# A change to a kernel

A Trainium2 kernel in raw Bass. Each change is traced through the code before it is run; then its result is given, and at the end why.

## The inputs

From the reference program:

~~~python
kernel_name = 'mk_cond_resid_d4_seqx_r2_3679d4'
~~~

The reference program's inputs, by name, type and shape:

~~~text
x: float32 [2, 2048, 512]
condB_zX: float32 [2]
condB_zY: float32 [2]
condB_zR: float32 [2]
itok_B_0_3: int32 [2]
itok_B_0_30: int32 [2]
itok_B_0_2: int32 [2]
L1_cond_lora_A: float32 [4, 16, 512]
L1_cond_lora_B: float32 [4, 512, 16]
L1_cond_lang_embed: float32 [4, 512]
L2_cond_W: float32 [32, 512, 512]
L2_cond_b: float32 [32, 512]
L3_cond_W1: float32 [512, 128]
L3_cond_b1: float32 [128]
L3_cond_v: float32 [128]
~~~

## The kernel

This version passes the check below. Parts that the changes do not touch are left out, as marked.

~~~python
from contextlib import ExitStack
import numpy as np
import concourse.bass as bass
from concourse import mybir
F32 = mybir.dt.float32
F32R = mybir.dt.float32r
I32 = mybir.dt.int32
ALU = mybir.AluOpType
ACT = mybir.ActivationFunctionType
AX_X = mybir.AxisListType.X
P = 128
NEG = -1.0e30
def fused_layers(nc, x, z_x, z_y, z_r, lang_ids, cat_ids, prompt_ids, lora_a, lora_b, lang_embed,
                 cat_w, cat_b, w1, b1, v, out):
    BATCH, S, D = x.shape
    RANK = lora_a.shape[1]
    ATT = w1.shape[1]
    KC = D // P
    T = 4
    ROWS = P * T
    GROUPS = S // ROWS
    NG = BATCH * GROUPS
    NBLK = S // P
    NHALF = T // 2
    assert (KC, NBLK, RANK, ATT) == (4, 16, 16, P) and T == KC
    with ExitStack() as ctx:
        def sb(name, shape, dt=F32):
            return ctx.enter_context(nc.sbuf_tensor(name, shape, dt))
        def sem(name):
            return ctx.enter_context(nc.semaphore(name))
# ... lines 31 to 72 left out
        def sb_at(name, shape, dt=F32):
            where = at[0]
            t = nc.alloc_sbuf_tensor_at(name, shape, dt, offset=where)
            at[0] += (int(np.prod(shape[1:])) * 4 + 63) // 64 * 64
            return t, where
        def over(name, shape, dt, where, end):
            assert where + int(np.prod(shape[1:])) * 4 <= end
            return nc.alloc_sbuf_tensor_at(name, shape, dt, offset=where)
        (y0, y_at), (y1, _) = [sb_at(f"y{i}", [P, T + 2, D + 2]) for i in range(2)]
        y = [y0, y1]
        quad = [sb_at(f"quad{i}", [P, NHALF, D])[0] for i in range(2)]
        lap, _ = sb_at("lap", [P, NHALF, D])
        (x1a, x1_at), (x1b, _) = [sb_at(f"x1_{i}", [P, NHALF, D]) for i in range(2)]
        x1 = [x1a, x1b]
        (xh0, xt0_at), (xl0, _) = sb_at("xt_hi0", [P, KC, ROWS], F32R), sb_at("xt_lo0", [P, KC, ROWS], F32R)
        (xh1, xt1_at), (xl1, _) = sb_at("xt_hi1", [P, KC, ROWS], F32R), sb_at("xt_lo1", [P, KC, ROWS], F32R)
# ... lines 89 to 97 left out
        a_st, _ = sb_at("a_st", [P, D], F32R)
        b_st, _ = sb_at("b_st", [P, D], F32R)
        g_end = at[0]
        w1_sb, _ = sb_at("w1_sb", [P, KC, ATT])
        c_st = [sb_at(f"c_st{b}", [64, D], F32R)[0] for b in range(BATCH)]
        ct, _ = sb_at("ct", [P, KC])
        pbias, _ = sb_at("pbias", [P, BATCH])
        h_t, _ = sb_at("h_t", [P, ROWS])
# ... lines 106 to 138 left out
        us1 = over("us1", [P, NBLK, P], F32R, g_at[1] + 8 * row, g_end)
        ph, pl, us = [ph0, ph1], [pl0, pl1], [us0, us1]
        banks = [ctx.enter_context(nc.psum_tensor(f"bank{i}", [P, 512], F32)) for i in range(8)]
        main_ps, pre_ps, tr_ps, sc_ps, misc = banks[0:3], banks[3], banks[4:6], banks[6], banks[7]
        z_ps = tr_ps[0]
        out_ps = main_ps + [sc_ps]
        sum_ps = pre_ps
        def piece_bank(b, i):
            if b:
                return misc
            return [misc, main_ps[1], main_ps[2], sc_ps][i % 4] if i < 6 else [misc, sc_ps][i % 2]
        idx_loaded = sem("idx_loaded")
        zs_loaded = sem("zs_loaded")
        vec_loaded = sem("vec_loaded")
        small_loaded = sem("small_loaded")
        w_loaded = [sem(f"w_loaded{b}") for b in range(BATCH)]
        y_loaded = [sem(f"y_loaded{i}") for i in range(2)]
        out_stored = [sem(f"out_stored{i}") for i in range(4)]
        pool_step = sem("pool_step")
# ... lines 158 to 172 left out
        lo_made = sem("lo_made")
        pre_made = sem("pre_made")
        tanh_made = sem("tanh_made")
# ... lines 176 to 189 left out
        arg_made = sem("arg_made")
# ... lines 191 to 208 left out
        N_VEC = BATCH + 2
        N_WLOAD = 7
        PIECES = 13
        BY_ACT = (6, 7, 8, 9, 10, 12)
        def count_of(mine, upto):
            return sum(1 for m in range(upto + 1) if mine(m))
        def read_by_act(k):
            return k % PIECES in BY_ACT
        def wait_piece_read(eng, k):
            if read_by_act(k):
                eng.wait_ge(piece_act, count_of(read_by_act, k))
            else:
                eng.wait_ge(piece_dve, count_of(lambda m: not read_by_act(m), k))
        def wait_x3(eng, blk):
            eng.wait_ge(x3_made, blk + 1)
        def low_by_pool(blk):
            return blk in POOL_LOWS
        def wait_low(eng, blk):
            if low_by_pool(blk):
                eng.wait_ge(xl_pool, count_of(low_by_pool, blk))
            else:
                eng.wait_ge(xl_dve, count_of(lambda m: not low_by_pool(m), blk))
        def shared_end(blk):
            return blk in SHARED_ENDS
        def wait_bank_taken(eng, blk):
            if shared_end(blk):
                eng.wait_ge(out_act, count_of(shared_end, blk))
            else:
                eng.wait_ge(out_dve, count_of(lambda m: not shared_end(m), blk))
        def wait_out(eng, blk):
            if shared_end(blk):
                eng.wait_ge(out_pool, count_of(shared_end, blk))
            else:
                eng.wait_ge(out_dve, count_of(lambda m: not shared_end(m), blk))
        def y_loads(n):
            g = n % GROUPS
            return (3 if g == 0 else 1) + (3 if g == GROUPS - 1 else 1) + 1
        def y_count(n):
            return 16 * sum(y_loads(m) for m in range(n % 2, n + 1, 2))
        def wait_low_buffer(eng, blk):
            b, q = divmod(blk, NBLK)
            if b:
                eng.wait_ge(pooled, NBLK * (b - 1) + q + 1)
            elif q < 4:
                eng.wait_ge(transposed, KC * NG)
            elif q < 12:
                eng.wait_ge(main_made, T * (NG - 1))
            else:
                eng.wait_ge(main_made, T * NG)
        def low_part(eng, blk):
            q = blk % NBLK
            wait_low_buffer(eng, blk)
            eng.wait_ge(xh_made, blk + 1)
            return eng.tensor_tensor(xl[q], x3[:, blk, :], xh[:, q, :].bitcast(F32), ALU.subtract)
        def turn_at(n):
            return {2: (0, 1), 3: (2, 3)} if n == 0 else {0: (0, 1), 1: (2, 3)}
        def max_bank(b, j):
            return misc if b == 0 else [misc, tr_ps[1]][j % 2]
        block = ctx.enter_context(nc.Block())
        @block.sync
        def _(sp):
            def load_group(n):
                b, g = divmod(n, GROUPS)
                r0 = g * ROWS
                t, s = y[n % 2], y_loaded[n % 2]
                if n >= 2:
                    sp.wait_ge(l0_step, 10 * (n - 1))
# ... lines 276 to 301 left out
            def load_weights(b):
                cat = sp.value_load(idx[0:1, b:b + 1], min_val=0, max_val=cat_w.shape[0] - 1)
                lang = sp.value_load(idx[0:1, BATCH + b:BATCH + b + 1], min_val=0, max_val=lora_a.shape[0] - 1)
                if b:
                    wait_piece_read(sp, PIECES * (b - 1) + 9)
                    sp.wait_ge(g_split, (KC + 1) * b)
                sp.dma_start(wg, cat_w[bass.ds(cat, 1)].rearrange("a (c p) o -> p (a c) o", p=P)
# ... lines 309 to 318 left out
            def load_embed(b):
                lang = sp.value_load(idx[0:1, BATCH + b:BATCH + b + 1], min_val=0, max_val=lora_a.shape[0] - 1)
                sp.dma_start(vec_rows[b * KC:(b + 1) * KC, :],
                             lang_embed[bass.ds(lang, 1)].rearrange("a (c p) -> (a c) p", p=P)
                             ).then_inc(vec_loaded, 16)
# ... lines 324 to 330 left out
            sp.dma_start(pid_i[:], prompt_ids.rearrange("(a n) -> a n", a=1).to_broadcast([P, BATCH])
                         ).then_inc(small_loaded, 16)
            sp.dma_start(w1_sb[:], w1.rearrange("(c p) a -> p c a", p=P)).then_inc(small_loaded, 16)
            for n in range(1, 4):
                load_group(n)
# ... lines 336 to 339 left out
        def _(pool):
            steps = [0]
            def step(ins):
                steps[0] += 1
                ins.then_inc(pool_step, 1)
            def link(ins):
                step(ins)
                pool.wait_ge(pool_step, steps[0])
# ... lines 348 to 362 left out
            def pads(n):
                pool.wait_ge(y_loaded[n % 2], y_count(n))
                pool.tensor_copy(y[n % 2][:, 1:T + 1, 0:D + 2:D + 1],
                                 y[n % 2][:, 1:T + 1, 2:D:D - 3]).then_inc(pads_made, 1)
# ... lines 367 to 383 left out
            link(pool.tensor_copy(row_nof[:], row_no[:]))
            pool.wait_ge(small_loaded, 32)
            link(pool.tensor_copy(pidf[:], pid_i[:]))
            link(pool.tensor_scalar(kind[:, 0, :], pidf[:], 0.0, None, ALU.is_equal))
# ... lines 388 to 414 left out
            def weights_of_sums(b):
                pool.wait_ge(e_split, b + 1)
                if b:
                    pool.wait_ge(sums_made, b)
                for i in range(4):
                    pool.tensor_copy(ew[:, 32 * i::P + 1], e_hi[:].bitcast(F32)).then_inc(ew_made, 1)
                    pool.tensor_copy(ew[:, 32 * i + NBLK::P + 1], e_lo[:].bitcast(F32)).then_inc(ew_made, 1)
            def end_block(blk):
                if shared_end(blk):
                    pool.wait_ge(out_act, count_of(shared_end, blk))
                    pool.tensor_tensor(ot[blk % 4], ot[blk % 4], x3[:, blk, :], ALU.add).then_inc(out_pool, 1)
# ... lines 426 to 437 left out
        def _(act):
# ... lines 439 to 441 left out
            for i, src in enumerate((b1, v)):
                act.dma_start(vec_rows[BATCH * KC + i:BATCH * KC + i + 1, :], src.rearrange("(a n) -> a n", a=1)
                              ).then_inc(vec_loaded, 16)
            def make_quad(n, h):
                b = n // GROUPS
                if n == 0 and h == 0:
                    act.wait_ge(coef_made, 1)
                act.wait_ge(pads_made, n + 1)
                if n:
                    act.wait_ge(l0_step, 10 * (n - 1) + 5 * (h + 1))
                act.activation(quad[h][:], y[n % 2][:, 1 + NHALF * h:1 + NHALF * (h + 1), 1:D + 1],
                               ACT.Identity, bias=coef[:, 1, b:b + 1], scale=coef[:, 0, b:b + 1]
                               ).then_inc(quad_made, 1)
            def split_hi(n, c):
                act.wait_ge(transposed, KC * n + c + 1)
                if n >= 2:
                    act.wait_ge(main_made, T * (n - 1))
                act.activation(xt_hi[n % 2][:, c, :], tr_ps[c % 2][:], ACT.Copy).then_inc(hi_made, 1)
            def build_cols(b):
                act.wait_ge(w_loaded[b], 16 * N_WLOAD)
                for i in range(4):
                    act.activation(l1w[b][:, :, 32 * i:32 * i + RANK], b_raw[b], ACT.Copy).then_inc(lhs_cols, 1)
                act.wait_ge(vec_made, 1)
                for i in range(2):
                    act.activation(l1w[b][:, :, 32 * i + RANK:32 * i + RANK + 1],
                                   vec[:, KC * b:KC * (b + 1)].rearrange("p (c o) -> p c o", o=1), ACT.Copy
                                   ).then_inc(lhs_cols, 1)
                if b:
                    act.wait_ge(piece_made, PIECES * (b - 1) + 6)
                act.activation(a_st[:], a_raw[b], ACT.Copy).then_inc(lhs_cols, 1)
            def piece(b, i):
                src = piece_bank(b, i)
                k = PIECES * b + i
                if i == 0:
                    act.wait_ge(piece_made, k + 1)
                    if b:
                        act.wait_ge(piece_made, PIECES * (b - 1) + 6)
                    act.activation(b_st[:], src[:], ACT.Copy).then_inc(piece_hi, 1)
                elif i == 1:
                    wait_piece_read(act, k)
                    act.activation(c_st[b][:], cbias[b][0:64, :], ACT.Copy).then_inc(piece_hi, 1)
                elif i < 6:
                    wait_piece_read(act, k)
                    act.activation(g_hi[b][:, i - 2, :], wg[:, i - 2, :], ACT.Copy).then_inc(piece_hi, 1)
                elif i < 10:
                    act.wait_ge(piece_made, k + 1)
                    if b and i == 6:
                        act.wait_ge(piece_made, PIECES * (b - 1) + 12)
                    act.activation(gt[:, i - 6, :], src[:], ACT.Copy).then_inc(piece_act, 1)
                elif i == 10:
                    act.wait_ge(piece_made, k + 1)
                    act.activation(ct[:], src[:, 0:KC], ACT.Copy).then_inc(piece_act, 1)
                elif i == 11:
                    act.wait_ge(piece_made, k + 1)
                    act.activation(gw_hi[b][:].rearrange("p c a -> p (c a)"), src[:], ACT.Copy).then_inc(piece_hi, 1)
                else:
                    act.wait_ge(piece_made, k + 1)
                    act.activation(pbias[:, b:b + 1], src[:, 0:1], ACT.Identity,
                                   bias=vec[:, BATCH * KC:BATCH * KC + 1]).then_inc(piece_act, 1)
            def tanh(n):
                b = n // GROUPS
                act.wait_ge(pre_made, n + 1)
                if n % GROUPS == 0:
                    wait_piece_read(act, PIECES * (b + 1) - 1)
                if n:
                    act.wait_ge(score_made, n)
                act.activation(h_t[:], pre_ps[:], ACT.Tanh, bias=pbias[:, b:b + 1]).then_inc(tanh_made, 1)
            def take_block(blk):
                act.wait_ge(main_made, blk + 1)
                if blk == 15:
                    wait_piece_read(act, 2 * PIECES - 3)
                if blk == 16:
                    wait_piece_read(act, 2 * PIECES - 1)
                    act.wait_ge(masks_made, 1)
                act.activation(x3[:, blk, :], main_ps[blk % 3][:], ACT.Copy).then_inc(x3_made, 1)
            def high_part(blk):
                q = blk % NBLK
                if blk == 0:
                    act.wait_ge(l0_step, 10 * NG)
                if blk >= NBLK:
                    act.wait_ge(pooled, blk - NBLK + 1)
                wait_x3(act, blk)
                act.activation(xh[:, q, :], x3[:, blk, :], ACT.Copy).then_inc(xh_made, 1)
            def soft_exp(b):
                act.wait_ge(soft_dve, 3 * b + 3)
                act.activation(e_f[:], esub[:], ACT.Exp).then_inc(e_made, 1)
            def zb_parts(b):
                act.wait_ge(soft_pe, 3 * b + 3)
                act.activation(zb[:, b, :], misc[:, 0:2], ACT.Copy).then_inc(zb_hi, 1)
            def chunk_exp(b, j):
                act.wait_ge(arg_made, 4 * b + j + 1)
                for i in (1, 0):
                    t = pu[:, j % 2, i, :, :]
                    act.activation(t, t, ACT.Exp).then_inc(exp_made, 1)
                if b and j == 0:
                    act.wait_ge(main_made, T * NG)
                c = slice(4 * j, 4 * j + 4)
                act.wait_ge(exp_made, 8 * b + 2 * j + 1)
                act.activation(us[b][:, c, :], pu[:, j % 2, 1, :, :], ACT.Copy).then_inc(wt_hi, 1)
                act.wait_ge(exp_made, 8 * b + 2 * j + 2)
                act.activation(ph[b][:, c, :], pu[:, j % 2, 0, :, :], ACT.Copy).then_inc(wt_hi, 1)
            def sums_hi(b):
                act.wait_ge(sums_made, b + 1)
                if b:
                    act.wait_ge(pooled, NBLK * b)
                act.activation(cs[:], sum_ps[:], ACT.Copy).then_inc(cs_hi, 1)
            def end_block(blk):
                if not shared_end(blk):
                    return
                b, q = divmod(blk, NBLK)
                act.wait_ge(pooled, blk + 1)
                act.wait_ge(rz_made, blk // 4 + 1)
                if blk >= 4:
                    act.wait_ge(out_stored[blk % 4], 16 * (blk // 4))
                act.activation(ot[blk % 4], out_ps[blk % 4][:], ACT.Copy, scale=rz[:, b, q:q + 1]
                               ).then_inc(out_act, 1)
            make_quad(0, 0)
            make_quad(0, 1)
            build_cols(0)
            make_quad(1, 0)
            piece(0, 0)
            for c in range(KC):
                split_hi(0, c)
            make_quad(1, 1)
            for i in range(1, 6):
                piece(0, i)
            for n in range(NG):
                for k in range(T):
                    if n == 0:
                        for i in LEAD_PIECES[k]:
                            piece(0, i)
                    if n + 1 < NG and k in turn_at(n):
                        for c in turn_at(n)[k]:
                            split_hi(n + 1, c)
                    if k == 0 and 1 <= n < NG - 2:
                        make_quad(n + 2, 1)
                    if k == 0 and n:
                        tanh(n)
                    if 1 <= n < 4:
                        for i in NEXT_PIECES[n - 1][k]:
                            piece(1, i)
                    if n == 5 and k == 1:
                        soft_exp(0)
                    if n == 6 and k == 0:
                        zb_parts(0)
                    take_block(T * n + k)
                    if n == 0 and k in (2, 3):
                        make_quad(2, k - 2)
                    if k == T - 1 and 1 <= n < NG - 3:
                        make_quad(n + 3, 0)
                    if n >= NG - 2:
                        for q in range(2):
                            high_part(2 * (T * (n - NG + 2) + k) + q)
                    if (n, k) in EXP_AT:
                        chunk_exp(0, EXP_AT[(n, k)])
                if n == 0:
                    tanh(0)
                    build_cols(1)
                    make_quad(3, 0)
            sums_hi(0)
            soft_exp(1)
            for q in range(NBLK):
                end_block(q)
                if q == 2:
                    zb_parts(1)
                if q >= 1:
                    high_part(NBLK + q - 1)
                if q in (7, 11, 15):
                    chunk_exp(1, q // 4 - 1)
            high_part(2 * NBLK - 1)
            chunk_exp(1, 3)
            sums_hi(1)
            for q in range(NBLK, 2 * NBLK):
                end_block(q)
        @block.tensor
        def _(pe):
            def piece(b, i):
                k = PIECES * b + i
                o = piece_bank(b, i)
                if b == 0:
                    if i >= 4:
                        wait_piece_read(pe, i - (4 if i < 6 else 2))
                    if i:
                        wait_piece_read(pe, {1: 0, 2: 0, 3: 0, 4: 0, 5: 0, 6: 5, 7: 5, 8: 5, 9: 5,
                                             10: 1, 11: 9, 12: 10}[i])
                else:
                    wait_piece_read(pe, k - 1)
                if i == 0:
                    pe.wait_ge(lhs_cols, 7 * (b + 1))
                    pe.wait_ge(lhs_built, b + 1)
                    for c in range(KC):
                        m = pe.matmul(o[:], l1w[b][:, c, :], wg[:, c, :], start=(c == 0), stop=(c == KC - 1))
                elif i == 1:
                    m = pe.matmul(o[:], sel[:, 0, :], b_st[:], start=True, stop=True)
                elif i < 6:
                    c = i - 2
                    m = pe.matmul(o[:], a_st[:, c * P:(c + 1) * P], b_st[:], start=True, stop=True)
                elif i < 10:
                    mc = i - 6
                    for c in range(KC):
                        m = pe.transpose(o[:, c * P:(c + 1) * P], wg[:, c, mc * P:(mc + 1) * P], ident[:])
                elif i == 10:
                    for c in range(KC):
                        m = pe.matmul(o[:, c:c + 1], cbias[b][0:1, c * P:(c + 1) * P], ones[0:1, 0:1],
                                      start=True, stop=True)
                elif i == 11:
                    for c in range(KC):
                        for mc in range(KC):
                            m = pe.matmul(o[:, c * P:(c + 1) * P], gt[:, mc, c * P:(c + 1) * P],
                                          w1_sb[:, mc, :], start=(mc == 0), stop=(mc == KC - 1))
                else:
                    for mc in range(KC):
                        m = pe.matmul(o[:, 0:1], w1_sb[:, mc, :], ct[:, mc:mc + 1],
                                      start=(mc == 0), stop=(mc == KC - 1))
                m.then_inc(piece_made, 1)
            def turn_chunk(n, c):
                if c == 0:
                    pe.wait_ge(l0_step, 10 * (n + 1))
                k = KC * n + c
                if k >= 2:
                    pe.wait_ge(lo_made, k - 1)
                rows = tr_ps[c % 2][:].rearrange("d (p t) -> d t p", t=T)
                for t in range(T):
                    m = pe.transpose(rows[:, t, :], x1[t // NHALF][:, t % NHALF, c * P:(c + 1) * P], ident[:])
                m.then_inc(transposed, 1)
            def three(out, hi, lo, r_hi, r_lo, first, last):
                pe.matmul(out, hi, r_hi, start=first, stop=False)
                pe.matmul(out, hi, r_lo, start=False, stop=False)
                return pe.matmul(out, lo, r_hi, start=False, stop=last)
            def pre_group(n):
                b, i = n // GROUPS, n % 2
                if n % GROUPS == 0:
                    wait_piece_read(pe, PIECES * b + 11)
                    wait_piece_read(pe, PIECES * b + 12)
                pe.wait_ge(lo_made, KC * (n + 1))
                if n:
                    pe.wait_ge(tanh_made, n)
                for c in range(KC):
                    m = three(pre_ps[:], gw_hi[b][:, c, :], gw_lo[b][:, c, :], xt_hi[i][:, c, :], xt_lo[i][:, c, :],
                              c == 0, c == KC - 1)
                m.then_inc(pre_made, 1)
            def main_block(n, k):
                b, i, blk = n // GROUPS, n % 2, T * n + k
                if k == 0:
                    pe.wait_ge(lo_made, KC * (n + 1))
                    if n % GROUPS == 0:
                        pe.wait_ge(g_split, (KC + 1) * (b + 1) if n else 1)
                if blk >= 3:
                    wait_x3(pe, blk - 3)
# ... lines 691 to 698 left out
            def score_rows(n, half):
                pe.wait_ge(tanh_made, n + 1)
                if n == GROUPS:
                    pe.wait_ge(soft_dve, 1)
                for k in (2 * half, 2 * half + 1):
                    m = pe.matmul(sc_ps[:, T * n + k:T * n + k + 1], h_t[:, k * P:(k + 1) * P],
                                  vec[:, BATCH * KC + 1:BATCH * KC + 2], start=True, stop=True)
                if half:
                    m.then_inc(score_made, 1)
            def soft_turn(b):
                pe.wait_ge(soft_dve, 3 * b + 1)
                if b:
                    pe.wait_ge(arg_made, 4 * b)
                pe.transpose(misc[0:NBLK, 0:P], sc[:, b, :], ident[:]).then_inc(soft_pe, 1)
            def soft_spread(b):
                pe.wait_ge(soft_dve, 3 * b + 2)
                pe.matmul(misc[:, 0:NBLK], ones[0:NBLK, :], diagb[:], start=True, stop=True)
                pe.matmul(misc[:, NBLK:2 * NBLK], rep[:], xb16[:], start=True, stop=True).then_inc(soft_pe, 1)
            def soft_zb(b):
                pe.wait_ge(e_spread, b + 1)
                pe.wait_ge(soft_dve, 3 * b + 3)
                pe.matmul(misc[:, 0:2], e_quad[:], ones[:, 0:2], start=True, stop=True).then_inc(soft_pe, 1)
            def chunk_max(b, j):
                if j == 0:
                    pe.wait_ge(soft_dve, 3 * b + 3)
                    pe.wait_ge(zb_made, b + 1)
                if j > b:
                    pe.wait_ge(arg_made, 4 * b + j - b)
                for k in range(4):
                    q = 4 * j + k
                    m = pe.matmul(max_bank(b, j)[:, k * P:(k + 1) * P],
                                  pick[:, q:q + 1].to_broadcast([32 + NBLK, P]), nm_st[:], start=True, stop=True)
                m.then_inc(nm_made, 1)
            def chunk_sum(b, j):
                k = 4 * b + j
                pe.wait_ge(wt_lo, 2 * (k + 1))
                if j == 0:
# ... lines 736 to 744 left out
            def sums(b, q):
                if q == 0:
                    pe.wait_ge(ew_made, 8 * (b + 1))
                    if b == 0:
                        pe.wait_ge(tanh_made, NG)
                    else:
                        pe.wait_ge(cs_made, b)
                wait_low(pe, NBLK * b + q)
                lhs = ew[:, q * P:(q + 1) * P]
                pe.matmul(sum_ps[:], lhs, xh[:, q, :], start=(q == 0), stop=False)
                m = pe.matmul(sum_ps[:], lhs, xl[q], start=False, stop=(q == NBLK - 1))
                if q == NBLK - 1:
                    m.then_inc(sums_made, 1)
            def pool_own(b, q):
                blk = NBLK * b + q
                if blk < 3:
                    wait_x3(pe, BATCH * NBLK - 3 + (blk + 1) % 3)
                elif blk == 3:
                    pe.wait_ge(soft_dve, 4)
                else:
                    wait_bank_taken(pe, blk - 4)
                o = out_ps[blk % 4][:]
                pe.matmul(o, ph[b][:, q, :], xh[:, q, :], start=True, stop=False)
                pe.matmul(o, ph[b][:, q, :], xl[q], start=False, stop=False)
                pe.matmul(o, pl[b][:, q, :], xh[:, q, :], start=False, stop=False)
            def pool_others(b, q):
                if q == 0:
                    pe.wait_ge(cs_made, b + 1)
                pe.matmul(out_ps[(NBLK * b + q) % 4][:], us[b][:, q, :], cs[:], start=False, stop=True
                          ).then_inc(pooled, 1)
# ... lines 775 to 788 left out
            pe.wait_ge(vec_loaded, 16 * N_VEC)
            pe.transpose(tr_ps[0][:, 0:BATCH * KC + 2], vec_rows, ident[0:BATCH * KC + 2, 0:BATCH * KC + 2]
                         ).then_inc(vec_rows_turned, 1)
            pe.wait_ge(vec_made, 1)
            piece(0, 0)
            for c in range(KC):
                turn_chunk(0, c)
            for i in range(1, 6):
                piece(0, i)
            pe.wait_ge(small_loaded, 32)
            for n in range(NG):
                if n:
                    pre_group(n)
                for k in range(T):
                    main_block(n, k)
                    if n == 0:
                        for i in LEAD_PIECES[k]:
                            piece(0, i)
                    if n + 1 < NG and k in turn_at(n):
                        for c in turn_at(n)[k]:
                            turn_chunk(n + 1, c)
                    if 1 <= n < 4:
                        for i in NEXT_PIECES[n - 1][k]:
                            piece(1, i)
                    if n == 1 and k == 0:
                        for half in range(2):
                            score_rows(0, half)
                    if n and k in (1, 2):
                        score_rows(n, k - 1)
                    if (n, k) == (4, 0):
                        soft_turn(0)
                    if (n, k) == (4, 2):
                        soft_spread(0)
                    if (n, k) == (5, 3):
                        soft_zb(0)
                    if (n, k) in MAX_AT:
                        chunk_max(0, MAX_AT[(n, k)])
                if n == 0:
                    pre_group(0)
            for q in range(NBLK):
                sums(0, q)
                if q == 1:
                    soft_turn(1)
                if q == 8:
                    soft_spread(1)
            def between(q):
                if q == 3:
                    soft_zb(1)
                if q in (5, 9, 13):
                    chunk_max(1, q // 4 - 1)
            pool_blocks(0, between)
            for q in range(NBLK):
                sums(1, q)
# ... lines 842 to 845 left out
        def _(dve):
            chain = [0]
            def link(ins):
                chain[0] += 1
                ins.then_inc(dve_step, 1)
                dve.wait_ge(dve_step, chain[0])
            def build_lhs(b):
                dve.wait_ge(w_loaded[b], 16 * N_WLOAD)
                for c in range(KC):
                    d = wg[:, c, c * P:(c + 1) * P]
                    dve.tensor_tensor(d, d, ident[:], ALU.add).then_inc(dve_step, 1)
                chain[0] += KC
                dve.wait_ge(lhs_cols, 7 * (b + 1))
                dve.tensor_tensor(a_st[64:P, :], a_raw[b][64:P, :], a_st[64:P, :].bitcast(F32), ALU.subtract
                                  ).then_inc(lhs_built, 1)
            def piece(b, i):
                k = PIECES * b + i
                src = piece_bank(b, i)
                if read_by_act(k):
                    return
                dve.wait_ge(piece_made, k + 1)
                if i == 0:
                    dve.wait_ge(piece_hi, 7 * b + 1)
                    for s in (32, 96):
                        m = dve.tensor_tensor(b_st[s:s + 32, :], src[s:s + 32, :], b_st[s:s + 32, :].bitcast(F32),
                                              ALU.subtract)
                elif i == 1:
                    m = dve.tensor_tensor(cbias[b], src[:], b_bc[b], ALU.add)
                elif i < 6:
                    m = dve.tensor_tensor(wg[:, i - 2, :], src[:], wg[:, i - 2, :], ALU.add)
                elif i == 11:
                    dve.wait_ge(piece_hi, 7 * b + 7)
                    m = dve.tensor_tensor(gw_lo[b][:].rearrange("p c a -> p (c a)"), src[:],
                                          gw_hi[b][:].rearrange("p c a -> p (c a)").bitcast(F32), ALU.subtract)
                m.then_inc(piece_dve, 1)
            def piece_low(b, i):
                dve.wait_ge(piece_hi, 7 * b + i + 1)
                if i == 1:
                    dve.tensor_tensor(c_st[b][32:64, :], cbias[b][32:64, :], c_st[b][32:64, :].bitcast(F32),
                                      ALU.subtract).then_inc(g_split, 1)
                else:
                    dve.tensor_tensor(g_lo[b][:, i - 2, :], wg[:, i - 2, :], g_hi[b][:, i - 2, :].bitcast(F32),
                                      ALU.subtract).then_inc(g_split, 1)
            def stencil(n, h, o):
                b = n // GROUPS
                t = y[n % 2]
                r = 1 + NHALF * h
                k = 10 * n + 5 * h
                if k + o:
                    dve.wait_ge(l0_step, k + o)
                if o == 0:
                    dve.wait_ge(pads_made, n + 1)
                    m = dve.tensor_tensor(lap[:], t[:, r:r + NHALF, 0:D], t[:, r:r + NHALF, 2:D + 2], ALU.add)
                elif o == 1:
                    dve.wait_ge(quad_made, 2 * n + h + 1)
                    m = dve.tensor_tensor(quad[h][:], quad[h][:], t[:, r:r + NHALF, 1:D + 1], ALU.mult)
                elif o == 2:
                    m = dve.scalar_tensor_tensor(lap[:], lap[:], zs[:, 0, b:b + 1], quad[h][:], ALU.mult, ALU.add)
                elif o == 3:
                    m = dve.tensor_tensor(quad[h][:], t[:, r - 1:r - 1 + NHALF, 1:D + 1],
                                          t[:, r + 1:r + 1 + NHALF, 1:D + 1], ALU.add)
                else:
                    if n:
                        dve.wait_ge(transposed, KC * n)
                    m = dve.scalar_tensor_tensor(x1[h][:], quad[h][:], zs[:, 1, b:b + 1], lap[:], ALU.mult, ALU.add)
                m.then_inc(l0_step, 1)
            def split_lo(n, c):
                dve.wait_ge(hi_made, KC * n + c + 1)
                if n >= 2:
                    dve.wait_ge(main_made, T * (n - 1))
                dve.tensor_tensor(xt_lo[n % 2][:, c, :], tr_ps[c % 2][:], xt_hi[n % 2][:, c, :].bitcast(F32),
                                  ALU.subtract).then_inc(lo_made, 1)
            def soft_take(b):
                dve.wait_ge(score_made, GROUPS * (b + 1))
                dve.tensor_copy(sc[:, b, :], sc_ps[:, b * NBLK:(b + 1) * NBLK]).then_inc(soft_dve, 1)
            def soft_scan(b):
                dve.wait_ge(soft_pe, 3 * b + 1)
                if b == 0:
                    dve.wait_ge(masks_made, 1)
                    link(dve.memset(sfx[:, P:P + 1], NEG))
                    link(dve.memset(nm_st[:].bitcast(F32), 0.0))
                link(dve.memset(pmx[:, 0:1], NEG))
                link(dve.tensor_copy(s16[:], misc[0:NBLK, 0:P]))
                dve.tensor_tensor_scan(sfx[:, P - 1::-1], s16[:, P - 1::-1], s16[:, P - 1::-1], NEG,
                                       ALU.max, ALU.max).then_inc(dve_step, 1)
                chain[0] += 1
                link(dve.tensor_tensor_scan(pmx[:, 1:P + 1], s16[:], s16[:], NEG, ALU.max, ALU.max))
                dve.tensor_scalar(diagb[:], ident[0:NBLK, 0:NBLK], pmx[:, P:P + 1], None, ALU.mult
                                  ).then_inc(dve_step, 1)
                chain[0] += 1
                dve.wait_ge(dve_step, chain[0])
                dve.tensor_scalar(xb16[:], bm[:, b, :], pmx[:, P:P + 1], None, ALU.add).then_inc(soft_dve, 1)
# ... lines 938 to 953 left out
            def soft_split(b):
                dve.wait_ge(e_made, b + 1)
                if b:
                    dve.wait_ge(soft_pe, 3 * b)
                dve.tensor_copy(e_quad[:].rearrange("p (g m) -> p g m", g=4)[:, :, 0:NBLK],
                                e_f[:].rearrange("p (o m) -> p o m", o=1).to_broadcast([P, 4, NBLK])
                                ).then_inc(e_spread, 1)
                if b:
                    dve.wait_ge(ew_made, 8 * b)
                link(dve.tensor_copy(e_hi[:], e_f[:]))
                dve.tensor_tensor(e_lo[:], e_f[:], e_hi[:].bitcast(F32), ALU.subtract).then_inc(e_split, 1)
            def zb_lows(b):
                dve.wait_ge(zb_hi, b + 1)
                for i in (32, 96):
                    m = dve.tensor_tensor(zb[i:i + 32, b, :], misc[i:i + 32, 0:2], zb[i:i + 32, b, :].bitcast(F32),
                                          ALU.subtract)
                m.then_inc(zb_made, 1)
            def chunk_args(b, j):
                dve.wait_ge(nm_made, 4 * b + j + 1)
                k = 4 * b + j
                if k >= 2:
                    dve.wait_ge(wt_lo, 2 * (k - 1))
                p = pu[:, j % 2, 0, :, :]
                for i in range(4):
                    dve.scalar_tensor_tensor(p[:, i, :], max_bank(b, j)[:, i * P:(i + 1) * P],
                                             sc[:, b, 4 * j + i:4 * j + i + 1], mask[:, b, :], ALU.add, ALU.add)
                dve.tensor_tensor(pu[:, j % 2, 1, :, :], max_bank(b, j)[:].rearrange("p (q i) -> p q i", q=4),
                                  bmb[:, 4 * j:4 * j + 4].rearrange("p (q o) -> p q o", o=1).to_broadcast([P, 4, P]),
                                  ALU.add).then_inc(arg_made, 1)
            def chunk_rz(b, j):
                dve.wait_ge(z_made, 4 * b + j + 1)
                c = slice(4 * j, 4 * j + 4)
                link(dve.tensor_tensor(zc[:, c], z_ps[:, 8 * j:8 * j + 8:2], count[:, b, c], ALU.mult))
                dve.reciprocal(rz[:, b, c], zc[:, c]).then_inc(rz_made, 1)
            def chunk_lo(b, j):
                c = slice(4 * j, 4 * j + 4)
                dve.wait_ge(wt_hi, 2 * (4 * b + j) + 2)
                dve.tensor_tensor(us[b][64:P, c, :], pu[64:P, j % 2, 1, :, :], us[b][64:P, c, :].bitcast(F32),
                                  ALU.subtract).then_inc(wt_lo, 1)
                dve.tensor_tensor(pl[b][:, c, :], pu[:, j % 2, 0, :, :], ph[b][:, c, :].bitcast(F32), ALU.subtract
                                  ).then_inc(wt_lo, 1)
            def sums_lo(b):
                dve.wait_ge(cs_hi, b + 1)
                for s in (32, 96):
                    m = dve.tensor_tensor(cs[s:s + 32, :], sum_ps[s:s + 32, :], cs[s:s + 32, :].bitcast(F32),
                                          ALU.subtract)
                m.then_inc(cs_made, 1)
            def end_block(blk):
                b, q = divmod(blk, NBLK)
                if q % 4 == 0:
                    chunk_rz(b, q // 4)
                if shared_end(blk):
                    return
                dve.wait_ge(pooled, blk + 1)
                dve.wait_ge(rz_made, blk // 4 + 1)
                if blk >= 4:
                    dve.wait_ge(out_stored[blk % 4], 16 * (blk // 4))
                dve.scalar_tensor_tensor(ot[blk % 4], out_ps[blk % 4][:], rz[:, b, q:q + 1], x3[:, blk, :],
                                         ALU.mult, ALU.add).then_inc(out_dve, 1)
            def low(blk):
                if not low_by_pool(blk):
                    low_part(dve, blk).then_inc(xl_dve, 1)
# ... lines 1016 to 1027 left out
            dve.wait_ge(vec_rows_turned, 1)
            dve.tensor_copy(vec[:], tr_ps[0][:, 0:BATCH * KC + 2]).then_inc(vec_made, 1)
            stencil(0, 0, 4)
            build_lhs(0)
# ... lines 1032 to 1045 left out
            for n in range(NG):
                ops = [(h, o) for h in range(2) for o in range(5)] if n + 2 < NG else []
                for k in range(T):
                    if n == 0:
                        for i in LEAD_PIECES[k]:
                            piece(0, i)
                    if 1 <= n < 4:
                        for i in lows_due:
                            piece_low(1, i)
                        lows_due = [i for i in NEXT_PIECES[n - 1][k] if 1 <= i < 6]
                    for _ in range((0, 0, 0, 2)[k] if n == 0 else (2, 1, 3, 4)[k]):
                        if ops:
                            stencil(n + 2, *ops.pop(0))
                    if n + 1 < NG and k in turn_at(n):
                        for c in turn_at(n)[k]:
                            split_lo(n + 1, c)
                    if 1 <= n < 4:
                        for i in NEXT_PIECES[n - 1][k]:
                            piece(1, i)
                    if (n, k) == (3, 3):
                        soft_take(0)
                    if (n, k) == (4, 1):
                        soft_scan(0)
                    if (n, k) == (4, 3):
                        soft_max(0)
                    if (n, k) == (5, 2):
                        soft_split(0)
                    if (n, k) == (6, 0):
                        zb_lows(0)
                    if (n, k) in LO_AT:
                        chunk_lo(0, LO_AT[(n, k)])
                    if (n, k) in ARGS_AT:
                        chunk_args(0, ARGS_AT[(n, k)])
                    if (n, k) == (7, 3):
                        soft_take(1)
                    for q in ROWS_LO_AT.get((n, k), ()):
                        low(q)
                if n == 0:
                    while ops:
                        stencil(2, *ops.pop(0))
                    build_lhs(1)
            soft_scan(1)
            for q in range(12, NBLK):
                low(q)
            soft_max(1)
            sums_lo(0)
            soft_split(1)
            for q in range(NBLK):
                end_block(q)
                if q == 2:
                    zb_lows(1)
                if q:
                    low(NBLK + q - 1)
                if q in (6, 10, 14):
                    chunk_args(1, q // 4 - 1)
                if q in (9, 13):
                    chunk_lo(1, q // 4 - 2)
            low(2 * NBLK - 1)
            chunk_lo(1, 2)
            chunk_args(1, 3)
            sums_lo(1)
            chunk_lo(1, 3)
            for q in range(NBLK, 2 * NBLK):
                end_block(q)
        @block.sync
        def _(sp):
            for blk in range(BATCH * NBLK):
                b, q = divmod(blk, NBLK)
                wait_out(sp, blk)
                sp.dma_start(out[b, q * P:(q + 1) * P, :], ot[blk % 4]).then_inc(out_stored[blk % 4], 16)
            for i in range(4):
                sp.wait_ge(out_stored[i], 16 * (BATCH * NBLK // 4))
POOL_LOWS = tuple(range(17, 30, 2))
MAX_AT = {(6, 1): 0, (6, 2): 1, (6, 3): 2, (7, 1): 3}
ARGS_AT = {(6, 1): 0, (6, 3): 1, (7, 0): 2, (7, 2): 3}
EXP_AT = {(6, 2): 0, (6, 3): 1, (7, 1): 2, (7, 2): 3}
LO_AT = {(6, 3): 0, (7, 0): 1, (7, 2): 2, (7, 3): 3}
ROWS_LO_AT = {(6, 2): (0, 1), (6, 3): (2, 3), (7, 0): (4, 5, 6), (7, 1): (7, 8, 9), (7, 2): (10, 11)}
SHARED_ENDS = (2, 5, 8, 11, 14, 18, 21, 24, 27)
LEAD_PIECES = [(6, 7), (8, 9), (10, 11), (12,)]
NEXT_PIECES = [[(), (0,), (1,), (2,)], [(3,), (4,), (5,), (6,)], [(7, 8), (9, 10), (11,), (12,)]]
_INS = ["x", "condB_zX", "condB_zY", "condB_zR", "itok_B_0_3", "itok_B_0_30", "itok_B_0_2", "L1_cond_lora_A",
        "L1_cond_lora_B", "L1_cond_lang_embed", "L2_cond_W", "L2_cond_b", "L3_cond_W1", "L3_cond_b1", "L3_cond_v"]
def kernel(**inputs):
    import concourse.bacc as bacc
    from concourse.bass_utils import run_bass_kernel_spmd
    nc = bacc.Bacc("TRN2", target_bir_lowering=False, num_devices=1, dynamic_dma_scratch_size=1024)
    arrays, args = {}, []
    for name in _INS:
        a = np.ascontiguousarray(inputs[name])
        arrays[f"in_{name}"] = a
        args.append(nc.dram_tensor(f"in_{name}", a.shape, mybir.dt.from_np(a.dtype), kind="ExternalInput").ap())
    shape = tuple(inputs["x"].shape)
    args.append(nc.dram_tensor("out", shape, F32, kind="ExternalOutput").ap())
    fused_layers(nc, *args)
    r = run_bass_kernel_spmd(nc, [arrays], core_ids=[0])
    return r.results[0]["out"]
~~~

## The check

Each version is built for the chip and then run in the instruction-level simulator with its race detector on. The run must end, and the outputs must be finite and agree with the reference within bounds. A version can fail by a data race, a semaphore race, a deadlock, NaN or inf, wrong values, a read of memory that it has not written, or a refusal by the build. The simulator fills memory that was never written with NaN and refuses most reads of bytes that still belong to an earlier tile.

## Change 1, to the kernel above

~~~diff
--- before.py
+++ after.py
@@ -145,7 +145,7 @@
         sum_ps = pre_ps
         def piece_bank(b, i):
             if b:
-                return misc
+                return pre_ps if i in IN_PRE_BANK else misc
             return [misc, main_ps[1], main_ps[2], sc_ps][i % 4] if i < 6 else [misc, sc_ps][i % 2]
         idx_loaded = sem("idx_loaded")
         zs_loaded = sem("zs_loaded")
@@ -261,9 +261,9 @@
             eng.wait_ge(xh_made, blk + 1)
             return eng.tensor_tensor(xl[q], x3[:, blk, :], xh[:, q, :].bitcast(F32), ALU.subtract)
         def turn_at(n):
-            return {2: (0, 1), 3: (2, 3)} if n == 0 else {0: (0, 1), 1: (2, 3)}
+            return {2: (0, 1), 3: (2, 3)} if n == 0 else {1: (0, 1), 2: (2, 3)}
         def max_bank(b, j):
-            return misc if b == 0 else [misc, tr_ps[1]][j % 2]
+            return [misc, tr_ps[1]][j % 2]
         block = ctx.enter_context(nc.Block())
         @block.sync
         def _(sp):
@@ -567,24 +567,24 @@
                 piece(0, i)
             for n in range(NG):
                 for k in range(T):
+                    if k == 0 and n:
+                        tanh(n)
+                    if n == 6 and k == 0:
+                        zb_parts(0)
+                    take_block(T * n + k)
                     if n == 0:
                         for i in LEAD_PIECES[k]:
                             piece(0, i)
                     if n + 1 < NG and k in turn_at(n):
                         for c in turn_at(n)[k]:
                             split_hi(n + 1, c)
-                    if k == 0 and 1 <= n < NG - 2:
-                        make_quad(n + 2, 1)
-                    if k == 0 and n:
-                        tanh(n)
                     if 1 <= n < 4:
                         for i in NEXT_PIECES[n - 1][k]:
                             piece(1, i)
+                    if k == 0 and 1 <= n < NG - 2:
+                        make_quad(n + 2, 1)
                     if n == 5 and k == 1:
                         soft_exp(0)
-                    if n == 6 and k == 0:
-                        zb_parts(0)
-                    take_block(T * n + k)
                     if n == 0 and k in (2, 3):
                         make_quad(2, k - 2)
                     if k == T - 1 and 1 <= n < NG - 3:
@@ -606,26 +606,26 @@
                     zb_parts(1)
                 if q >= 1:
                     high_part(NBLK + q - 1)
-                if q in (7, 11, 15):
+                if q in (7, 11):
                     chunk_exp(1, q // 4 - 1)
             high_part(2 * NBLK - 1)
+            chunk_exp(1, 2)
             chunk_exp(1, 3)
             sums_hi(1)
             for q in range(NBLK, 2 * NBLK):
                 end_block(q)
         @block.tensor
         def _(pe):
-            def piece(b, i):
+            def piece(b, i, n=0):
                 k = PIECES * b + i
                 o = piece_bank(b, i)
-                if b == 0:
-                    if i >= 4:
-                        wait_piece_read(pe, i - (4 if i < 6 else 2))
-                    if i:
-                        wait_piece_read(pe, {1: 0, 2: 0, 3: 0, 4: 0, 5: 0, 6: 5, 7: 5, 8: 5, 9: 5,
-                                             10: 1, 11: 9, 12: 10}[i])
-                else:
-                    wait_piece_read(pe, k - 1)
+                if i:
+                    wait_piece_read(pe, PIECES * b + READS_PIECE[i])
+                if b and i in IN_PRE_BANK:
+                    pe.wait_ge(tanh_made, n + 1)
+                before = [m for m in range(k) if piece_bank(*divmod(m, PIECES)) is o]
+                if before:
+                    wait_piece_read(pe, before[-1])
                 if i == 0:
                     pe.wait_ge(lhs_cols, 7 * (b + 1))
                     pe.wait_ge(lhs_built, b + 1)
@@ -645,6 +645,7 @@
                         m = pe.matmul(o[:, c:c + 1], cbias[b][0:1, c * P:(c + 1) * P], ones[0:1, 0:1],
                                       start=True, stop=True)
                 elif i == 11:
+                    pe.wait_ge(small_loaded, 32)
                     for c in range(KC):
                         for mc in range(KC):
                             m = pe.matmul(o[:, c * P:(c + 1) * P], gt[:, mc, c * P:(c + 1) * P],
@@ -676,6 +677,8 @@
                 pe.wait_ge(lo_made, KC * (n + 1))
                 if n:
                     pe.wait_ge(tanh_made, n)
+                if 2 <= n <= 4:
+                    wait_piece_read(pe, PIECES + max(i for i in IN_PRE_BANK if i <= LAST_PIECE[n - 2]))
                 for c in range(KC):
                     m = three(pre_ps[:], gw_hi[b][:, c, :], gw_lo[b][:, c, :], xt_hi[i][:, c, :], xt_lo[i][:, c, :],
                               c == 0, c == KC - 1)
@@ -722,8 +725,10 @@
                 if j == 0:
                     pe.wait_ge(soft_dve, 3 * b + 3)
                     pe.wait_ge(zb_made, b + 1)
-                if j > b:
-                    pe.wait_ge(arg_made, 4 * b + j - b)
+                if j == 1 and b == 0:
+                    pe.wait_ge(lo_made, KC * NG)
+                if 4 * b + j >= 2:
+                    pe.wait_ge(arg_made, 4 * b + j - 1)
                 for k in range(4):
                     q = 4 * j + k
                     m = pe.matmul(max_bank(b, j)[:, k * P:(k + 1) * P],
@@ -795,7 +800,6 @@
                 turn_chunk(0, c)
             for i in range(1, 6):
                 piece(0, i)
-            pe.wait_ge(small_loaded, 32)
             for n in range(NG):
                 if n:
                     pre_group(n)
@@ -809,7 +813,7 @@
                             turn_chunk(n + 1, c)
                     if 1 <= n < 4:
                         for i in NEXT_PIECES[n - 1][k]:
-                            piece(1, i)
+                            piece(1, i, n)
                     if n == 1 and k == 0:
                         for half in range(2):
                             score_rows(0, half)
@@ -827,9 +831,9 @@
                     pre_group(0)
             for q in range(NBLK):
                 sums(0, q)
-                if q == 1:
+                if q == 3:
                     soft_turn(1)
-                if q == 8:
+                if q == 11:
                     soft_spread(1)
             def between(q):
                 if q == 3:
@@ -1053,12 +1057,16 @@
                         for i in lows_due:
                             piece_low(1, i)
                         lows_due = [i for i in NEXT_PIECES[n - 1][k] if 1 <= i < 6]
-                    for _ in range((0, 0, 0, 2)[k] if n == 0 else (2, 1, 3, 4)[k]):
-                        if ops:
-                            stencil(n + 2, *ops.pop(0))
+                    first = (0, 0, 0, 2)[k] if n == 0 else (3, 1, 0, 3)[k]
+                    then = 3 if n and k == 2 else 0
+                    for o in ops[:first]:
+                        stencil(n + 2, *o)
                     if n + 1 < NG and k in turn_at(n):
                         for c in turn_at(n)[k]:
                             split_lo(n + 1, c)
+                    for o in ops[first:first + then]:
+                        stencil(n + 2, *o)
+                    ops = ops[first + then:]
                     if 1 <= n < 4:
                         for i in NEXT_PIECES[n - 1][k]:
                             piece(1, i)
@@ -1072,17 +1080,17 @@
                         soft_split(0)
                     if (n, k) == (6, 0):
                         zb_lows(0)
+                    if (n, k) == (7, 3):
+                        soft_take(1)
                     if (n, k) in LO_AT:
                         chunk_lo(0, LO_AT[(n, k)])
                     if (n, k) in ARGS_AT:
                         chunk_args(0, ARGS_AT[(n, k)])
-                    if (n, k) == (7, 3):
-                        soft_take(1)
                     for q in ROWS_LO_AT.get((n, k), ()):
                         low(q)
                 if n == 0:
-                    while ops:
-                        stencil(2, *ops.pop(0))
+                    for o in ops:
+                        stencil(2, *o)
                     build_lhs(1)
             soft_scan(1)
             for q in range(12, NBLK):
@@ -1096,13 +1104,14 @@
                     zb_lows(1)
                 if q:
                     low(NBLK + q - 1)
-                if q in (6, 10, 14):
+                if q in (6, 10):
                     chunk_args(1, q // 4 - 1)
                 if q in (9, 13):
                     chunk_lo(1, q // 4 - 2)
             low(2 * NBLK - 1)
+            chunk_args(1, 2)
+            chunk_args(1, 3)
             chunk_lo(1, 2)
-            chunk_args(1, 3)
             sums_lo(1)
             chunk_lo(1, 3)
             for q in range(NBLK, 2 * NBLK):
@@ -1116,6 +1125,17 @@
             for i in range(4):
                 sp.wait_ge(out_stored[i], 16 * (BATCH * NBLK // 4))
 POOL_LOWS = tuple(range(17, 30, 2))
+MAX_AT = {(6, 1): 0, (6, 3): 1, (7, 0): 2, (7, 1): 3}
+ARGS_AT = {(6, 1): 0, (6, 3): 1, (7, 0): 2, (7, 1): 3}
+EXP_AT = {(6, 2): 0, (6, 3): 1, (7, 1): 2, (7, 2): 3}
+LO_AT = {(6, 3): 0, (7, 0): 1, (7, 2): 2, (7, 3): 3}
+ROWS_LO_AT = {(6, 3): (0, 1, 2, 3), (7, 0): (4, 5), (7, 1): (6, 7, 8), (7, 2): (9, 10, 11)}
+SHARED_ENDS = (2, 5, 8, 11, 14, 18, 21, 24, 27)
+LEAD_PIECES = [(6, 7), (8, 9), (10, 11), (12,)]
+NEXT_PIECES = [[(), (0,), (1, 2), (3,)], [(4,), (5, 6), (7, 8), (9,)], [(10,), (11,), (12,), ()]]
+LAST_PIECE = [max(sum(group, ())) for group in NEXT_PIECES]
+IN_PRE_BANK = (1, 6, 8)
+READS_PIECE = {1: 0, 2: 0, 3: 0, 4: 0, 5: 0, 6: 5, 7: 5, 8: 5, 9: 5, 10: 1, 11: 9, 12: 10}
 MAX_AT = {(6, 1): 0, (6, 2): 1, (6, 3): 2, (7, 1): 3}
 ARGS_AT = {(6, 1): 0, (6, 3): 1, (7, 0): 2, (7, 2): 3}
 EXP_AT = {(6, 2): 0, (6, 3): 1, (7, 1): 2, (7, 2): 3}
~~~

### Trace

1. The diff, hunk by hunk.
 - `piece_bank(1, i)` gives `pre_ps` for i in `IN_PRE_BANK`, else `misc`.
 - `turn_at(n>=1)` moves the turns to k=1,2. `max_bank` alternates `misc` and `tr_ps[1]` for b=0 also.
 - Activation queue: `tanh` and `zb_parts(0)` go ahead of `take_block`, which goes ahead of pieces and splits. `make_quad(n+2,1)` goes later. `chunk_exp(1,2)` moves.
 - PE `piece` takes its waits from `READS_PIECE`, from `tanh_made` and from the previous user of the bank. `small_loaded` moves into piece 11.
 - `pre_group` for n=2..4 gets a piece-read wait through `LAST_PIECE`. `chunk_max` waits change. `soft_turn(1)` and `soft_spread(1)` move. `piece(1, i, n)` passes n.
 - DVE: the stencil trips are split around `split_lo`, and `soft_take(1)`, `chunk_args(1,·)` and `chunk_lo(1,2)` are reordered.
 - Module tables: eleven lines are inserted between `POOL_LOWS` and the existing `MAX_AT`. No line is removed.

2. Tables. The last hunk's header is `-1116,6 +1125,17`: six context lines, eleven additions. The old `MAX_AT`, `ARGS_AT` and `EXP_AT` appear as context after the new lines, and the old `LO_AT` to `NEXT_PIECES` follow untouched. Python executes both sets, so when `fused_layers` runs, the last assignment holds: `NEXT_PIECES = [[(), (0,), (1,), (2,)], [(3,), (4,), (5,), (6,)], [(7, 8), (9, 10), (11,), (12,)]]`. `LAST_PIECE` is computed once, between the two, from the new table: group maxima 3, 9, 12, giving `[3, 9, 12]`. The schedule really in force has last pieces 2, 6, 12. Question: does any wait depend on these agreeing? It is taken up in step 7.

3. Pieces of b=0 on PE. Banks in order 0..12: misc, main1, main2, sc, misc, main1, misc, sc, misc, sc, misc, sc, misc. Piece 4 waits for the read of 0, piece 5 for 1, piece 6 for 4 and 5, piece 7 for 3 and 5, piece 8 for 6, piece 11 for 9, piece 12 for 10. Each bank's previous reader is covered by `before[-1]`, and operands by `READS_PIECE`. Piece 11 reads `w1_sb` after `pe.wait_ge(small_loaded, 32)`, while `pre_group(0)` and piece 12 come later. In the n=0 trip the Activation engine runs `take_block(k)` and then its lead pieces, as PE issues `main_block(0,k)` and then the pieces. No cycle arises there.

4. Stencil against turns, n=1. `ops` has ten entries for group 3. k=0 takes indices 0–2, k=1 takes 3, k=2 takes 4–6 after `split_lo`, and k=3 takes 7–9. Index 4 is (h=0, o=4), which waits `transposed >= 12`. PE makes `turn_chunk(2,0..1)` at k=1 and `(2,2..3)` at k=2, bringing the count to 12 without needing index 4. `make_quad(3,1)` needs `l0_step >= 30`, reached when group 2 was finished at n=0. `make_quad(4,0)` at n=1,k=3 needs 35, reached by index 4. `turn_chunk(3,0)` at n=2,k=1 needs 40, reached at n=1,k=3. These waits are all met.

5. Pre bank, first use. At n=1,k=2 under the table in force, PE issues `piece(1,1,1)` into `pre_ps`. It waits `tanh_made >= 2`. `tanh(1)` runs at k=0 on the Activation queue and needs `pre_made >= 2` and `score_made >= 1`; PE supplied both earlier, in `pre_group(1)` and in `score_rows(0, ·)` at n=1,k=0. So the bank's reader has finished before piece 1 overwrites it.

6. `pre_group(2)`: `LAST_PIECE[0]` is 3, and the largest member of (1, 6, 8) not above 3 is 1. The wait is on `piece_dve` for k=14: seven from b=0 (0–5 and 11) plus two, so 9. DVE's `piece(1,1)` at n=1,k=2 supplies the ninth. Its `piece_made` of 15 was issued by PE at n=1,k=2, before this wait. This wait passes in spite of the mismatch.

7. `pre_group(3)`: `LAST_PIECE[1]` is 9, so the maximum is 8, and the call is `wait_piece_read(pe, 13 + 8)`. Since 21 % 13 = 8 is in `BY_ACT`, this is `pe.wait_ge(piece_act, count_of(read_by_act, 21))`. Counting: b=0 gives 6, 7, 8, 9, 10, 12, which is 6. b=1 gives 6, 7, 8, which is 3. The required value is 9.
 Who can raise it? By the end of n=2 PE has issued pieces (1,0) to (1,6), with (1,6) at n=2,k=3. It waits there for the read of 18 and `tanh_made >= 3`, and both come, since `tanh(2)` follows `pre_group(2)` and `score_rows(1,1)`. `piece_made` therefore reaches 13 + 7 = 20. The Activation engine reads piece (1,6), and `piece_act` is 7.

8. Can Activation get from 7 to 9 without PE? Its next increments are in `piece(1,7)` and `piece(1,8)`, each behind `act.wait_ge(piece_made, k + 1)`, that is 21 and 22. Those matmul groups come from PE's `NEXT_PIECES[2][0] = (7, 8)`, in the loop at n=3,k=0, which follows `pre_group(3)` and `main_block(3, 0)` in program order on the same queue. PE's semaphore wait stops PE itself, and nothing later on that queue issues. Activation meanwhile stops even sooner, in `tanh(3)` at `pre_made >= 4`, which only `pre_group(3)` supplies. The cycle is closed: PE waits on `piece_act` 9, Activation waits on `pre_made` 4 and `piece_made` 22.

9. Could another increment meet the wait? In the printed code `piece_act` is raised only in `piece` on Activation, for i in 6–10 and 12; all six of b=0 are counted. The unseen parts of PE are `main_block`'s tail, `chunk_sum`, `pool_blocks`, the setup and the end of PE's program. The PE loop body that calls `piece(1, i, n)` is printed in full, and no other call there issues pieces 7 or 8. The hang does not depend on timing.

10. Anything sooner? For misc in b=1, piece 0 waits for the read of k=12, piece 2 for piece 0's read, and 3, 4, 5 each for the previous one. Piece 6 in the pre bank waits for piece 1's read and for `tanh_made >= 3`. `b_st` is overwritten on Activation only after `piece_made` 6. `tr_ps` turns still wait on `lo_made`. No unordered pair shows before n=3.

11. Later places. The old `MAX_AT` at (6,2) now targets `tr_ps[1]` for j=1 with a wait `lo_made >= 32`. Group 7's turns come at n=6, k=1 and 2, and turning precedes `chunk_max` within a trip, so that wait could be met. The changed `chunk_max` waits and the b=1 tail all lie past n=3 on PE and are not reached.

12. Weighing. The override of `NEXT_PIECES` below a `LAST_PIECE` derived from the other table makes `pre_group(3)` wait for a piece its own queue issues afterwards. This is certain on every schedule and is met before any of the later suspicions. The forecast is that PE, Activation and then all other queues stop at n=3, and the run ends in a deadlock.

Verdict before the run: it deadlocks (chance of passing: 2 in 100).

### Result

The version deadlocked.

~~~text
DeadlockException: Deadlock detected!
simulate(): machine quiescent with 39 timeline(s) still parked — deadlock:
  core 0 I-1379: parked on SemWait { wait: SyncWait { sync_type: semaphore, id: 137, ant_name: Some("piece_act"), wait_mode: sem_ge_imm, wait_value: Some(9), wait_reg: None }, receive_overhead_ns: 29 }
  core 0 I-236: parked on SemWait { wait: SyncWait { sync_type: semaphore, id: 121, ant_name: Some("l0_step"), wait_mode: sem_ge_imm, wait_value: Some(60), wait_reg: None }, receive_overhead_ns: 0 }
  core 0 I-2601: parked on SemWait { wait: SyncWait { sync_type: semaphore, id: 127, ant_name: Some("hi_made"), wait_mode: sem_ge_imm, wait_value: Some(17), wait_reg: None }, receive_overhead_ns: 11 }
  core 0 I-399: parked on SemWait { wait: SyncWait { sync_type: semaphore, id: 107, ant_name: Some("y_loaded1"), wait_mode: sem_ge_imm, wait_value: Some(256), wait_reg: None }, receive_overhead_ns: 35 }
~~~

## Trying a fix

Steps 2, 7 and 8 found it: I-1379, waiting for `piece_act` 9, is `pre_group(3)`; `hi_made` 17 is DVE's `split_lo(4, 0)` behind it. The four printed waits are only part of 39. A repair must remove the superseded tables, so `NEXT_PIECES` matches `LAST_PIECE`.

~~~diff
--- before.py
+++ after.py
@@ -1137,12 +1137,4 @@
 IN_PRE_BANK = (1, 6, 8)
 READS_PIECE = {1: 0, 2: 0, 3: 0, 4: 0, 5: 0, 6: 5, 7: 5, 8: 5, 9: 5, 10: 1, 11: 9, 12: 10}
-MAX_AT = {(6, 1): 0, (6, 2): 1, (6, 3): 2, (7, 1): 3}
-ARGS_AT = {(6, 1): 0, (6, 3): 1, (7, 0): 2, (7, 2): 3}
-EXP_AT = {(6, 2): 0, (6, 3): 1, (7, 1): 2, (7, 2): 3}
-LO_AT = {(6, 3): 0, (7, 0): 1, (7, 2): 2, (7, 3): 3}
-ROWS_LO_AT = {(6, 2): (0, 1), (6, 3): (2, 3), (7, 0): (4, 5, 6), (7, 1): (7, 8, 9), (7, 2): (10, 11)}
-SHARED_ENDS = (2, 5, 8, 11, 14, 18, 21, 24, 27)
-LEAD_PIECES = [(6, 7), (8, 9), (10, 11), (12,)]
-NEXT_PIECES = [[(), (0,), (1,), (2,)], [(3,), (4,), (5,), (6,)], [(7, 8), (9, 10), (11,), (12,)]]
 _INS = ["x", "condB_zX", "condB_zY", "condB_zR", "itok_B_0_3", "itok_B_0_30", "itok_B_0_2", "L1_cond_lora_A",
         "L1_cond_lora_B", "L1_cond_lang_embed", "L2_cond_W", "L2_cond_b", "L3_cond_W1", "L3_cond_b1", "L3_cond_v"]
~~~

With the later tables gone, PE issues pieces 7 and 8 at n=2, k=2, and Activation reads them there, so `piece_act` reaches 9 before `pre_group(3)`. The new `MAX_AT` puts `chunk_max(0, 1)` after the last splits, and the `arg_made` and `wt_lo` counts close. The risk is the tail after n=3, never run so far: `chunk_args(1, 3)` now precedes `chunk_lo(1, 2)`, and the matching PE lines are left out. That risk looks small. Chance of passing: 87 in 100.

The patched version passed the check.

The run confirms that with one set of tables every wait has a supplier, the tail past n=3 included; it was not run on a chip. The patch cures the fault by deletion alone, adds no wait and gives up no part of the change: the intended schedule now takes effect. The risk named for `chunk_args(1, 3)` rested on left-out PE lines and did not come true. The forecast's "must" is too strong: computing `LAST_PIECE` below the last assignment of `NEXT_PIECES` would by the code also break this cycle, but it would keep the old schedule, and it was not run. Removing the other old tables was not tested alone.

## Why change 1 failed

A queue cannot wait for work that it issues later itself, as the code's program order shows. Before the change `pre_group` had no wait on a piece of b=1 beyond 11 and 12, since those pieces stayed in `misc`, and `NEXT_PIECES` was assigned once. A chip would hang too, since the Trainium skill's hang page names unsatisfiable semaphore waits as a cause; not run there.

The trace in hindsight. The forecast was right. Step 2 found the rebound table, and steps 7 and 8 decided it. Step 9 leaned partly on left-out PE parts, and the message bears out that nothing raised `piece_act` to 9 before the queues stopped. Step 11's doubt about the old `MAX_AT` stays unsettled: the failing run stopped before it, and the patched version drops that table.

To carry over. When a change inserts new module-level tables, look for an older assignment of the same name further down, and check that values derived in between still describe the table the loops use. Then count each derived wait against what the waiting queue has issued by that point.
